# A change to a kernel

A Trainium2 kernel in raw Bass for eight cores. Each change is traced through the code before it is run; then its result is given, and at the end why.

## The inputs

From the reference program:

~~~python
kernel_name = 'mk_adaln_d1_jaxref_1024_b7b79e'
def setup_inputs(seed: int = 0):
    np.random.seed(seed)
    _w = jnp.asarray
    def _L0_attn_setup():
        import jax, jax.numpy as jnp
        import numpy as np
        HID = 1024
        HEADS = 16
        HEAD_DIM = HID // HEADS
        key = jax.random.key(seed)
        ks = jax.random.split(key, 6)
        N, S = (4, 4096)
        scale = 1.0 / np.sqrt(HID)
        return {'x': jax.random.normal(ks[0], (N, S, HID), dtype=jnp.float32), 'Wq': jax.random.normal(ks[1], (HID, HID), dtype=jnp.float32) * scale, 'Wk': jax.random.normal(ks[2], (HID, HID), dtype=jnp.float32) * scale, 'Wv': jax.random.normal(ks[3], (HID, HID), dtype=jnp.float32) * scale, 'Wo': jax.random.normal(ks[4], (HID, HID), dtype=jnp.float32) * scale, 'bo': jnp.zeros((HID,), dtype=jnp.float32)}
    _L0_attn_in = _L0_attn_setup()
    def _L0_ffn_setup():
        import jax, jax.numpy as jnp
        import numpy as np
        B, S, D, E, K = (4, 2048, 1024, 8, 2)
        EPS, W_THRES, TEMP = (0.0001, 0.1, 1.0)
        key = jax.random.key(seed)
        k1, k2, k3, k4, k5 = jax.random.split(key, 5)
        x = jax.random.normal(k1, (B, S, D), dtype=jnp.float32)
        gate_W = jax.random.normal(k2, (D, E), dtype=jnp.float32) * 0.02
        gate_b = jnp.zeros((E,), dtype=jnp.float32)
        expert_W = jax.random.normal(k3, (E, D, D), dtype=jnp.float32) * 0.02
        expert_b = jnp.zeros((E, D), dtype=jnp.float32)
        return {'x': x, 'gate_W': gate_W, 'gate_b': gate_b, 'expert_W': expert_W, 'expert_b': expert_b}
    _L0_ffn_in = _L0_ffn_setup()
    _L0_c = _w((lambda *s: np.random.randn(*s).astype(np.float32) * 0.05)(16, 1024))
    _L0_wmod = _w((lambda *s: np.random.randn(*s).astype(np.float32) * 0.05)(1024, 6 * 1024) * (1024 ** -0.5))
    _d = {
        "L0_attn_x": _L0_attn_in["x"],
        "L0_attn_Wq": _L0_attn_in["Wq"],
        "L0_attn_Wk": _L0_attn_in["Wk"],
        "L0_attn_Wv": _L0_attn_in["Wv"],
        "L0_attn_Wo": _L0_attn_in["Wo"],
        "L0_attn_bo": _L0_attn_in["bo"],
        "L0_ffn_gate_W": _L0_ffn_in["gate_W"],
        "L0_ffn_gate_b": _L0_ffn_in["gate_b"],
        "L0_ffn_expert_W": _L0_ffn_in["expert_W"],
        "L0_ffn_expert_b": _L0_ffn_in["expert_b"],
        "L0_c": _L0_c,
        "L0_wmod": _L0_wmod,
    }
    _x0 = _d["L0_attn_x"]
    _d["L0_attn_x"] = jax.random.normal(jax.random.fold_in(jax.random.key(seed), 1), (16, 2048, 1024), dtype=_x0.dtype)
    del _x0
    return _d
~~~

## The kernel

This version passes the check below. Parts that the changes do not touch are left out, as marked.

~~~python
import numpy as np
import concourse.bass as bass
import concourse.mybir as mybir
from concourse.bass_utils import run_bass_kernel_spmd
F32 = mybir.dt.float32
BF16 = mybir.dt.bfloat16
I32 = mybir.dt.int32
U8 = mybir.dt.uint8
AF = mybir.ActivationFunctionType
ALU = mybir.AluOpType
AX = mybir.AxisListType
HID = 1024
HEADS = 16
HD = 64
NCHUNK = 8
N_SEQ = 2
# ... lines 17 to 20 left out
SEQ = 2048
NT = SEQ // 128
NU = N_SEQ * NT
TRASH = 128
# ... lines 25 to 33 left out
NTH = [sum(1 for m, _ in ORDER[:i + 1] if m == n) for i, (n, _) in enumerate(ORDER)]
NI = len(ORDER)
C_TRI, C_M, C_J, C_J128, C_IOTA, C_P, C_TOK, C_RST, C_ONE, C_SEL, C_DIAG, C_END = np.cumsum(
    [0, 64, 16, NJ, NJ, 128, 1, NT, NEXP * NT, NEXP, HEADS, 128]).tolist()
LN = 8
X1 = 9
MID = 8
RT_D, RT_M, RT_WT, RT_POS, RT_E, RT_OH, RT = 4, 10, 31, 37, 42, 42, 77
# ... lines 42 to 49 stand in the diff
    nc = bass.Bass("TRN2", target_bir_lowering=False,
                   dynamic_dma_scratch_size=16384)
    def din(name, shape):
        return nc.dram_tensor(name, shape, F32, kind="ExternalInput").ap()
    dx = din("x", [N_SEQ * SEQ, HID])
    dwq = din("wq", [HID, HID])
    dwk = din("wk", [HID, HID])
    dwvt = din("wvt", [HID, HID])
# ... lines 58 to 64 left out
    dwmod = din("wmod", [HID, 6 * HID])
# ... lines 66 to 68 left out
    dout = [nc.dram_tensor(f"out{n}", [TRASH + SEQ, HID], F32, kind="ExternalOutput").ap()
            for n in range(N_SEQ)]
    h2scr = [nc.dram_tensor(f"h2scr{n}", [TRASH + SEQ, HID], BF16).ap() for n in range(N_SEQ)]
    modscr = nc.dram_tensor("modscr", [N_SEQ * 6, HID], BF16).ap()
    def wview(d):
        return d.rearrange("(k p) f -> p k f", p=128)
# ... lines 75 to 77 left out
    def at(name, shape, dtype, off):
        return nc.alloc_sbuf_tensor_at(name, shape, dtype, offset=START + off).ap()
    W16 = 16384
    EXP = at("EXP", [128, NEXP, W16], U8, 0)
    WK = at("WK", [128, NCHUNK, HID], BF16, 0)
    WQ = at("WQ", [128, NCHUNK, HID], BF16, W16)
    WVT = at("WVT", [128, NCHUNK, HID], BF16, 2 * W16)
    WVP = [at("WVP0", [128, NCHUNK, HID], BF16, 3 * W16),
           at("WVP1", [128, NCHUNK, HID], BF16, W16)]
# ... lines 87 to 100 stand in the diff
    ball8 = at("ball8", [NEXP, HID], BF16, SC + 26624)
# ... lines 102 to 107 stand in the diff
    t2 = at("t2", [128, HID], F32, RE + 8192)
# ... lines 109 to 121 stand in the diff
        size = int(np.prod(shape[1:])) * (2 if dtype == BF16 else 4)
        a = at(name, shape, dtype, top)
        top += -(-size // 32) * 32
        return a
    garep = place_at("garep", [128, HID], BF16)
    cb1rep = place_at("cb1rep", [128, HID], BF16)
    sbrep = place_at("sbrep", [128, HID], BF16)
# ... lines 129 to 134 stand in the diff
    gbrep = place_at("gbrep", [128, NEXP], F32)
    ctsb = place_at("ctsb", [128, NCHUNK, N_SEQ], F32)
    csil = place_at("csil", [128, NCHUNK, N_SEQ], BF16)
    lnst = [place_at(f"lnst{i}", [128, 16], F32) for i in range(3)]
    ffst = [place_at(f"ffst{i}", [128, 16], F32) for i in range(2)]
    bd8 = place_at("bd8", [128, 128], BF16)
    att = place_at("att", [16, 128], BF16)
    e16 = place_at("e16", [16, 64], F32)
    idx = [place_at(f"idx{n}", [128, NJ], I32) for n in range(N_SEQ)]
# ... lines 144 to 174 left out
    RTS = [Routing(0, 7 * W16), Routing(1, WO_AT)]
    psA = nc.alloc_psum_tensor("psA", [128, 1024], F32).ap()
    psB = nc.alloc_psum_tensor("psB", [128, 1024], F32).ap()
    psC = nc.alloc_psum_tensor("psC", [128, 1024], F32).ap()
    psT = nc.alloc_psum_tensor("psT", [128, 1024], BF16).ap()
    psG = nc.alloc_psum_tensor("psG", [128, 512], F32).ap()
# ... lines 181 to 186 stand in the diff
    d_id = sem("d_id")
    d_cst = sem("d_cst")
    d_cst2 = sem("d_cst2")
# ... lines 190 to 197 stand in the diff
    d_xb = [sem(f"d_xb{i}") for i in range(3)]
    d_xo = [sem(f"d_xo{i}") for i in range(4)]
# ... lines 200 to 204 left out
    d_gb = [sem(f"d_gb{n}") for n in range(N_SEQ)]
    d_hg = [sem(f"d_hg{i}") for i in range(NHG)]
    d_y = [sem(f"d_y{n}") for n in range(N_SEQ)]
# ... lines 208 to 215 stand in the diff
    t_fd = sem("t_fd")
    t_v = sem("t_v")
# ... lines 218 to 220 left out
    t_wt = sem("t_wt")
    t_tb = sem("t_tb")
# ... lines 223 to 228 stand in the diff
    v_rs = sem("v_rs")
    v_ln = sem("v_ln")
    v_mid = sem("v_mid")
    v_fd = sem("v_fd")
    v_x1 = sem("v_x1")
    v_rt = sem("v_rt")
    v_y = sem("v_y")
    s_sil = sem("s_sil")
# ... lines 237 to 244 stand in the diff
    s_T2 = sem("s_T2")
    s_gx = sem("s_gx")
    s_ht = sem("s_ht")
    def pe(t):
        def mod_first():
            def part(j, n, k, ps):
                for h in range(2):
                    m = t.matmul(halves(ps)[h],
                                 csil[:, k, n:n + 1].to_broadcast([128, 128]),
                                 WMB[j][:, k, 512 * h:512 * h + 512],
                                 start=(k == 0), stop=(k == NCHUNK - 1))
                if k == NCHUNK - 1:
                    m.then_inc(t_md, 1)
            t.wait_ge(s_sil, 1)
            for k in range(NCHUNK):
                t.wait_ge(s_wc, k + 1)
                part(0, 0, k, psA)
                part(0, 1, k, psB)
# ... lines 263 to 337 stand in the diff
            c, h = divmod(v, 2)
            ps = psAB[v % 2] if n == 0 else psC
            if v == 0:
# ... lines 341 to 347 stand in the diff
                t.wait_ge(v_fd, 16)
            else:
                t.wait_ge(s_v, NT + v)
            for k in range(NCHUNK):
                for q in range(2):
                    m = t.matmul(halves(ps)[q], WVP[n][:, k, 128 * c:128 * c + 128],
                                 H1T[n][:, k, 1024 * h + 512 * q:1024 * h + 512 * q + 512],
                                 start=(k == 0), stop=(k == NCHUNK - 1))
            m.then_inc(t_v, 1)
        def output(i):
            n, a = divmod(i, NT)
            ps = psAB[i % 2]
# ... lines 360 to 367 left out
            for m8 in range(NCHUNK):
                for h in range(2):
                    t.matmul(halves(ps)[h], SCR[:, a, m8, :], WO[:, m8, 512 * h:512 * h + 512],
                             start=(m8 == 0), stop=False)
            for h in range(2):
                m = t.matmul(halves(ps)[h], onesb[0:1, :], halves(borow)[h],
                             start=False, stop=True)
            m.then_inc(t_o, 1)
        def turn2(i):
            t.wait_ge(v_x1, X1 * (i + 1))
# ... lines 378 to 384 stand in the diff
            m.then_inc(t_T2, 1)
        def gate(i):
            n, u = divmod(i, NT)
            t.wait_ge(s_T2, i + 1)
            if u == 0:
                if n == 0:
                    t.wait_ge(v_mid, MID + 1)
                else:
                    t.wait_ge(s_v, NU)
# ... lines 394 to 426 left out
        def turn3(i):
            if i >= 2:
                t.wait_ge(s_ht, i - 1)
            elif i == 0:
                t.wait_ge(s_T2, NU)
# ... lines 432 to 436 left out
        def expert(i, pieces):
# ... lines 438 to 445 left out
            if i < 2:
                t.wait_ge(v_x1, X1 * NU)
# ... lines 448 to 450 left out
            for w in range(16):
                k, h = divmod(w, 2)
                t.matmul(halves(y)[h], hgT[i % 3][:, k, :], pieces[w][0],
                         start=(k == 0), stop=False)
                if ev is not None:
                    nxt.append(piece(ev, w))
            for h in range(2):
                m = t.matmul(halves(y)[h], eone[n][0:NEXP, j:j + 1].to_broadcast([NEXP, 128]),
                             halves(ball8)[h], start=False, stop=True)
# ... lines 460 to 493 stand in the diff
            if a < NU:
                output(a)
            if 2 <= a < NT + 2:
                values(1, a - 2)
            if 2 <= a < NU + 2:
# ... lines 499 to 520 left out
    def dve(v):
        def cc(a, n):
            return cst[:, a:a + n]
        def bc(ap, k, shape):
            return ap.unsqueeze(k).to_broadcast(shape)
        def mod_first():
# ... lines 527 to 536 stand in the diff
            v.tensor_scalar_add(ca1rep[1], psA, 1.0).then_inc(v_rep, 1)
# ... lines 538 to 551 stand in the diff
                v.wait_ge(v_rs, b + 1)
                v.scalar_tensor_tensor(mrow[0], mrow[1], 2.0, ps,
                                       ALU.mult, ALU.mult).then_inc(v_rs, 1)
                v.wait_ge(v_rs, b + 2)
                v.tensor_scalar_max(mrow[0], mrow[0], 0.25).then_inc(v_rs, 1)
# ... lines 557 to 564 stand in the diff
            if i >= 3:
                v.wait_ge(v_ln, LN * (i - 2))
            for h in range(2):
                v.bn_stats(c[:, 6 * h:6 * h + 6], halves(x)[h]).then_inc(v_ln, 1)
            v.wait_ge(v_ln, b + 2)
# ... lines 570 to 597 stand in the diff
            v.wait_ge(v_mid, b + 3)
            v.tensor_scalar(e16[:, 32:48], e16[:, 0:16], e16[:, 16:17], None,
                            ALU.subtract).then_inc(v_mid, 1)
            v.wait_ge(s_exp, n + 1)
            v.reduce_sum(e16[:, 17:18], e16[:, 32:48], axis=AX.X).then_inc(v_mid, 1)
            v.wait_ge(v_mid, b + 5)
            v.reciprocal(e16[:, 18:19], e16[:, 17:18]).then_inc(v_mid, 1)
            v.wait_ge(v_mid, b + 6)
            v.tensor_scalar(att.rearrange("p (l b) -> p l b", l=8),
                            bc(e16[:, 32:48], 1, [16, 8, 16]), e16[:, 18:19], None,
                            ALU.mult).then_inc(v_mid, 1)
        def block_diagonal(n):
# ... lines 610 to 622 stand in the diff
            x, c = xo[XO[i]], ffst[i % 2]
            v.wait_ge(t_o, i + 1)
# ... lines 625 to 627 left out
            if i == 0:
                v.wait_ge(t_sel, 2)
            else:
                v.wait_ge(v_x1, b)
            v.tensor_mul(t2, psAB[i % 2], garep).then_inc(v_x1, 1)
# ... lines 633 to 636 left out
            for h in range(2):
                v.bn_stats(c[:, 6 * h:6 * h + 6], halves(x)[h]).then_inc(v_x1, 1)
# ... lines 639 to 642 left out
            v.scalar_tensor_tensor(t2, x, c[:, 12:13], cb1rep,
                                   ALU.subtract, ALU.mult).then_inc(v_x1, 1)
# ... lines 645 to 650 left out
            v.scalar_tensor_tensor(h2b[i % 2], t2, c[:, 15:16], sbrep,
                                   ALU.mult, ALU.add).then_inc(v_x1, 1)
        U8 = [128, NT, NEXP]
        U88 = [128, NT, NEXP, NEXP]
        def choose(n):
# ... lines 656 to 659 left out
            if n == 0:
                v.wait_ge(d_cst2, 4 * 16)
                v.wait_ge(t_v, NU)
            else:
                v.wait_ge(t_o, NU)
# ... lines 665 to 676 left out
            v.tensor_tensor(r.B[1].rearrange("p (u g) -> p u g", u=NT),
                            r.B[1].rearrange("p (u g) -> p u g", u=NT),
                            bc(cc(C_TRI, 64), 1, [128, NT, 64]), ALU.mult).then_inc(v_rt, 1)
# ... lines 680 to 682 left out
            v.reduce_sum(r.K, A4, axis=AX.X).then_inc(v_rt, 1)
# ... lines 684 to 686 left out
            v.reduce_sum(r.m, r.P, axis=AX.X).then_inc(v_rt, 1)
# ... lines 688 to 690 left out
            v.tensor_tensor(r.P, r.P, bc(r.n, 2, U8), ALU.mult).then_inc(v_rt, 1)
# ... lines 692 to 694 left out
            v.tensor_tensor(r.P, r.P, r.M, ALU.mult).then_inc(v_rt, 1)
            v.wait_ge(v_rt, b + 15)
            v.reduce_sum(r.m, r.P, axis=AX.X).then_inc(v_rt, 1)
# ... lines 698 to 700 left out
            v.scalar_tensor_tensor(r.W, r.P, 0.5, bc(r.n, 2, U8),
                                   ALU.mult, ALU.mult).then_inc(v_rt, 1)
# ... lines 703 to 706 left out
            v.tensor_tensor(r.Q2, r.Q, bc(r.W, 1, [128, 2, NT, NEXP]),
                            ALU.mult).then_inc(v_rt, 1)
# ... lines 709 to 711 left out
        def place(n):
# ... lines 713 to 717 left out
            v.tensor_copy(r.T, psG[:, 256:384].rearrange("p (u e) -> p e u", u=NT)).then_inc(v_rt, 1)
            v.wait_ge(v_rt, b + 23)
            v.tensor_tensor_scan(r.I.rearrange("p e u -> p (e u)"), cc(C_RST, 128),
                                 r.T.rearrange("p e u -> p (e u)"), 0.0,
                                 ALU.mult, ALU.add).then_inc(v_rt, 1)
# ... lines 723 to 728 left out
            v.reduce_sum(cnt, r3, axis=AX.X).then_inc(v_rt, 1)
            v.wait_ge(v_rt, b + 27)
            v.tensor_tensor_scan(cum, cc(C_ONE, NEXP), cnt, 0.0, ALU.mult, ALU.add).then_inc(v_rt, 1)
# ... lines 732 to 734 left out
            v.scalar_tensor_tensor(r.I, bc(bas, 2, EM), 128.0, r.T,
                                   ALU.mult, ALU.add).then_inc(v_rt, 1)
# ... lines 737 to 740 left out
            v.tensor_tensor(r.Q2, r.Q, bc(r.R, 1, [128, 2, NT, NEXP]),
                            ALU.mult).then_inc(v_rt, 1)
# ... lines 743 to 749 left out
            v.tensor_scalar_add(r.pos, r.pos, 2.0 ** 23).then_inc(v_rt, 1)
            v.wait_ge(v_rt, b + 35)
            v.tensor_scalar(r.j, r.pos, -2.0 ** 23, 128.0, ALU.add,
                            ALU.mult).then_inc(v_rt, 1)
            v.wait_ge(v_rt, b + 36)
            v.tensor_tensor(r.pos, r.slot, r.j, ALU.subtract).then_inc(v_rt, 1)
            JE = [128, NJ, NEXP]
            je = r.B[0][:, 0:NJ * NEXP].rearrange("p (j e) -> p j e", j=NJ)
            v.tensor_tensor(je, bc(cum, 1, JE), bc(cc(C_J, NJ), 2, JE), ALU.is_le).then_inc(v_rt, 1)
            v.wait_ge(v_rt, b + 38)
            v.reduce_sum(r.E, je, axis=AX.X).then_inc(v_rt, 1)
            v.wait_ge(v_rt, b + 39)
            v.tensor_scalar_min(r.E, r.E, float(NEXP - 1)).then_inc(v_rt, 1)
            v.wait_ge(v_rt, b + 40)
            v.tensor_scalar(eone[n], r.E, cc(C_P, 1), None, ALU.is_equal).then_inc(v_rt, 1)
            v.tensor_scalar(eoff[n], r.E, 0.0, None, ALU.add).then_inc(v_rt, 1)
        def onehot(n, c):
# ... lines 767 to 779 left out
            v.tensor_tensor(rhs[:, :, 0, :], oj, bc(cc(C_TOK + u, 4), 2, AJ),
                            ALU.mult).then_inc(v_rt, 1)
            v.tensor_tensor(rhs[:, :, 1, :], oj, bc(r.wk[:, s], 2, AJ),
                            ALU.mult).then_inc(v_rt, 1)
# ... lines 784 to 786 left out
        def finish(n):
# ... lines 788 to 793 left out
            v.scalar_tensor_tensor(idx[n], r.E, cc(C_P, 1), tab[:, 0:NJ],
                                   ALU.mult, ALU.add).then_inc(v_rt, 1)
            v.tensor_copy(wsl[n], tab[:, NJ:2 * NJ]).then_inc(v_rt, 1)
        def combine(i):
# ... lines 798 to 806 left out
            elif i == 4:
                for k in range(2):
                    v.wait_ge(d_h2w[k], 16 * NT)
            elif i == 5:
                v.wait_ge(t_g, NU)
            v.scalar_tensor_tensor(ysb[i % NYS], psAB[i % 2], wsl[n][:, j:j + 1],
                                   gb2[n], ALU.mult, ALU.mult).then_inc(v_y, 1)
# ... lines 814 to 834 stand in the diff
            out_tile(i)
            if i == 17:
# ... lines 837 to 845 left out
        for i in range(NI):
# ... lines 847 to 852 left out
            elif i == 6:
                finish(1)
    def act(s):
        def mod_first():
            s.wait_ge(d_ct, 16)
            s.activation(csil, ctsb, AF.Silu).then_inc(s_sil, 1)
# ... lines 859 to 864 stand in the diff
            s.activation(c[:, 14:15], c[:, 13:14], AF.Sqrt).then_inc(s_ln, 1)
        def turned(i):
            n, u = divmod(i, NT)
# ... lines 868 to 880 stand in the diff
        def values(n, v):
            c, h = divmod(v, 2)
            ps = psAB[v % 2] if n == 0 else psC
# ... lines 884 to 886 left out
            for po in range(2):
                src = ps[64 * po:64 * po + 64, :].rearrange("p (sg m j) -> p j m sg", m=8, j=2)
# ... lines 889 to 896 left out
        def turned2(i):
# ... lines 898 to 900 left out
            else:
                s.wait_ge(d_modw, 64)
            s.activation(h2T.rearrange("p k t -> p (k t)"), psT, AF.Copy).then_inc(s_T2, 1)
        def gate_exps(n):
            s.wait_ge(v_rt, RT * n + RT_D)
            s.activation(RTS[n].P, RTS[n].P, AF.Exp).then_inc(s_gx, 1)
# ... lines 907 to 921 stand in the diff
                exps(1)
        for a in range(NU + 2):
# ... lines 924 to 927 left out
            if a < NU:
# ... lines 929 to 932 left out
        for i in range(NI):
            s.wait_ge(t_tr, i + 1)
            if i >= 3:
                s.wait_ge(t_y, i - 2)
# ... lines 937 to 948 stand in the diff
        def gather(i):
            n, j = ORDER[i]
# ... lines 951 to 961 left out
        def scatter(i):
# ... lines 963 to 966 left out
                    g.wait_ge(d_x1w[k], 16 * sum(b == k for b in XO[:NT * (n + 1)]))
            if NTH[i] > 1:
# ... lines 969 to 994 stand in the diff
        load_expert(5)
# ... lines 996 to 998 left out
        g.wait_ge(t_v, NU)
# ... lines 1000 to 1017 left out
    def sp(y):
        def ln_load(i):
            if i >= 3:
                y.wait_ge(v_ln, LN * (i - 3) + 5)
            y.dma_start(xb[i % 3], dx[128 * i:128 * i + 128, :]).then_inc(d_xb[i % 3], 16)
# ... lines 1023 to 1027 left out
        def out_load(i):
            b = XO[i]
            if XON[i] > 1:
# ... lines 1031 to 1038 stand in the diff
            y.wait_ge(v_x1, X1 * i + 2)
            y.dma_start(dout[n][r:r + 128, :], xo[XO[i]]).then_inc(d_x1w[XO[i]], 16)
        def h2_store(i):
            n, u = divmod(i, NT)
            r = TRASH + 128 * u
# ... lines 1044 to 1067 stand in the diff
                out_load(i + 3)
            elif XO_LATE <= i + 1 < NU:
                out_load(i + 1)
# ... lines 1071 to 1083 left out
        y.wait_ge(d_z, 64)
# ... lines 1085 to 1111 left out
        Wq.reshape(HID, HEADS, HD).transpose(0, 2, 1).reshape(HID, HID), dtype=f32)
    wk_p = np.ascontiguousarray(
        Wk.reshape(HID, HEADS, HD).transpose(0, 2, 1).reshape(HID, HID), dtype=f32)
    wvt_p = np.ascontiguousarray(
        Wv.T.reshape(HEADS, 8, 8, HID).transpose(1, 2, 0, 3).reshape(HID, HID), dtype=f32)
# ... lines 1117 to 1155 left out
~~~

## The check

Each version is built for the chip and then run in the instruction-level simulator with its race detector on. The run must end, and the outputs must be finite and agree with the reference within bounds. A version can fail by a data race, a semaphore race, a deadlock, NaN or inf, wrong values, a read of memory that it has not written, or a refusal by the build. The simulator fills memory that was never written with NaN and refuses most reads of bytes that still belong to an earlier tile.

## Change 1, to the kernel above

~~~diff
--- before.py
+++ after.py
@@ -42,8 +42,8 @@
 XO_LATE = 26
 XO = [i % (4 if i < XO_LATE else 2) for i in range(NU)]
 XON = [XO[:i + 1].count(b) for i, b in enumerate(XO)]
-ROW_AT = {8: 2, 13: 3, 19: 4, 22: 5}
-FOLD_AT = 24
+ROW2_AT = 9
+GA, GE = 4, 9
 def halves(ap):
     return ap[:, 0:512], ap[:, 512:1024]
 def build_program():
@@ -87,14 +87,13 @@
     H1T = [at(f"H1T{n}", [128, NCHUNK, SEQ], BF16, (4 + 2 * n) * W16) for n in range(N_SEQ)]
     WM = at("WM", [128, 2, NCHUNK, HID], F32, 4 * W16)
     WMB = [at("WMB0", [128, NCHUNK, HID], BF16, 3 * W16),
-           at("WMB1", [128, NCHUNK, HID], BF16, 2 * W16)]
+           at("WMB1", [128, NCHUNK, HID], BF16, W16)]
     SC = NEXP * W16
     SCR = at("SCR", [128, HEADS, 8, 128], BF16, SC)
-    xb = [at(f"xb{i}", [128, HID], F32, SC + 4096 * i) for i in range(3)]
-    t1 = at("t1", [128, HID], F32, SC + 12288)
-    hb = [at(f"hb{i}", [128, HID], BF16, SC + 16384 + 2048 * i) for i in range(2)]
-    ksb = [at(f"ksb{i}", [128, HID], BF16, SC + 20480 + 2048 * i) for i in range(2)]
-    qsb = [at(f"qsb{i}", [128, HID], BF16, SC + 24576 + 2048 * i) for i in range(2)]
+    HR = at("HR", [128, NT, HID], BF16, SC)
+    WM4 = [at(f"WM4{i}", [128, NCHUNK, HID], BF16, SC + W16 * i) for i in range(2)]
+    xb = [at(f"xb{i}", [128, HID], F32, 2 * W16 + 4096 * i) for i in range(3)]
+    t1 = at("t1", [128, HID], F32, 2 * W16 + 12288)
     hg = [at(f"hg{i}", [128, HID], BF16, SC + 2048 * i) for i in range(NHG)]
     hgT = [at(f"hgT{i}", [128, NCHUNK, 128], BF16, SC + 16384 + 2048 * i) for i in range(3)]
     gb2 = [at(f"gb2{n}", [128, HID], BF16, SC + 22528 + 2048 * n) for n in range(N_SEQ)]
@@ -102,6 +101,7 @@
     ysb = [at("ysb0", [128, HID], F32, SC + 28672)]
     WO_AT = SC + 2 * W16
     WO = at("WO", [128, NCHUNK, HID], BF16, WO_AT)
+    G = at("G", [128, NCHUNK, HID], BF16, WO_AT)
     RE = WO_AT + W16
     xo = ([at(f"xo{i}", [128, HID], F32, RE + 4096 * i) for i in range(2)]
           + [at(f"xo{i}", [128, HID], F32, 8192 + 4096 * (i - 2)) for i in (2, 3)])
@@ -109,13 +109,15 @@
     h2b = [at(f"h2b{i}", [128, HID], BF16, RE + 12288 + 2048 * i) for i in range(2)]
     h2T = at("h2T", [128, NCHUNK, 128], BF16, RE + 16384)
     ysb += [at(f"ysb{i}", [128, HID], F32, RE + 4096 * (i - 1)) for i in range(1, NYS)]
-    esb = at("esb", [128, 128], F32, RE + 8192)
-    mrow = [at(f"mrow{i}", [N_SEQ, HID], F32, RE + 4096 * i) for i in range(2)]
+    sarep = [at(f"sarep{n}", [128, HID], BF16, RE + 2048 * n) for n in range(N_SEQ)]
+    ca1rep = [at(f"ca1rep{n}", [128, HID], BF16, RE + 4096 + 2048 * n) for n in range(N_SEQ)]
+    mrow = [at(f"mrow{i}", [N_SEQ, HID], F32, RE + 8192 + 4096 * i) for i in range(2)]
     mrowb = at("mrowb", [N_SEQ, HID], BF16, RE + 16384)
-    sarep = [at("sarep0", [128, HID], BF16, SC + 28672), at("sarep1", [128, HID], BF16, RE + 12288)]
-    ca1rep = [at("ca1rep0", [128, HID], BF16, SC + 30720), at("ca1rep1", [128, HID], BF16, RE + 14336)]
-    zero = at("zero", [128, HID], F32, RE + 8192)
-    zerob = at("zerob", [128, HID], BF16, RE + 4096)
+    tsb = [at(f"tsb{i}", [128, 512], BF16, RE + 18432 + 1024 * i) for i in range(2)]
+    esb = at("esb", [128, 128], F32, RE + 20480)
+    nid = at("nid", [128, HID], BF16, RE + 22528)
+    zero = at("zero", [128, HID], F32, SC + 16384)
+    zerob = at("zerob", [128, HID], BF16, SC + 20480)
     top = RE + 18432
     def place_at(name, shape, dtype):
         nonlocal top
@@ -129,6 +131,7 @@
     borow = place_at("borow", [1, HID], BF16)
     cst = place_at("consts", [128, C_END], F32)
     id128 = place_at("id128", [128, 128], BF16)
+    idS = place_at("idS", [128, 128], BF16)
     trib = place_at("trib", [128, 128], BF16)
     onesb = place_at("onesb", [128, 128], BF16)
     gatew = place_at("gatew", [128, NCHUNK, NEXP], BF16)
@@ -181,6 +184,23 @@
     psAB = (psA, psB)
     psH = (psT, psC[:, 512:1024].bitcast(BF16))
     psL = (psG[:, 0:128], psC[:, 0:128])
+    psM = (psT.bitcast(F32), psC)
+    G_A = [(0, 0, 512, psA[:, 0:512], True), (0, 512, 1024, psA[:, 512:1024], True),
+           (1, 128, 640, psB[:, 0:512], True), (1, 640, 1024, psB[:, 512:896], False),
+           (7, 896, 1024, psB[:, 896:1024], True), (4, 512, 1024, psC[:, 0:512], True)]
+    G_B = [(2, 256, 768, psC[:, 512:1024], True), (2, 768, 1024, psG[:, 0:256], False),
+           (6, 768, 1024, psG[:, 256:512], True)]
+    G_C = [(3, 384, 896, psA[:, 0:512], True), (3, 896, 1024, psA[:, 512:640], False),
+           (5, 640, 1024, psA[:, 640:1024], True)]
+    BANK_A = [(psA[:, 0:512], 0), (psA[:, 512:1024], None), (psB[:, 0:512], 0),
+              (psB[:, 512:1024], 3), (psC[:, 0:512], 0)]
+    BANK_B = [(psC[:, 512:1024], 0), (psG, 2)]
+    BANK_C = [(psA[:, 0:512], 0), (psA[:, 512:1024], 1)]
+    OUT_A = [(0, 0, 1024, psA), (1, 128, 1024, psB[:, 0:896]),
+             (7, 896, 1024, psB[:, 896:1024]), (4, 512, 1024, psC[:, 0:512])]
+    OUT_B = [(2, 256, 768, psC[:, 512:1024]), (2, 768, 1024, psG[:, 0:256]),
+             (6, 768, 1024, psG[:, 256:512]), (3, 384, 1024, psA[:, 0:640]),
+             (5, 640, 1024, psA[:, 640:1024])]
     def sem(name):
         return nc.alloc_semaphore(name)
     d_ct = sem("d_ct")
@@ -190,8 +210,9 @@
     d_wm = [[sem(f"d_wm{j}{k}") for k in range(NCHUNK)] for j in range(2)]
     d_wmj = sem("d_wmj")
     d_modw = sem("d_modw")
-    d_wk = [sem(f"d_wk{k}") for k in range(NCHUNK)]
-    d_wq = [sem(f"d_wq{k}") for k in range(NCHUNK)]
+    d_wk = sem("d_wk")
+    d_wq = sem("d_wq")
+    d_wm4 = sem("d_wm4")
     d_wo = sem("d_wo")
     d_wvt = sem("d_wvt")
     d_z = sem("d_z")
@@ -208,8 +229,10 @@
     t_md = sem("t_md")
     t_row = sem("t_row")
     t_T = sem("t_T")
-    t_k = sem("t_k")
-    t_q = sem("t_q")
+    t_ga = sem("t_ga")
+    t_gb = sem("t_gb")
+    t_gt = sem("t_gt")
+    t_t = sem("t_t")
     t_e = sem("t_e")
     t_sel = sem("t_sel")
     t_att = sem("t_att")
@@ -223,6 +246,7 @@
     t_tr = sem("t_tr")
     t_y = sem("t_y")
     v_one = sem("v_one")
+    v_nid = sem("v_nid")
     v_wc = sem("v_wc")
     v_rep = sem("v_rep")
     v_row = sem("v_row")
@@ -237,8 +261,10 @@
     s_wc = sem("s_wc")
     s_ln = sem("s_ln")
     s_T = sem("s_T")
-    s_k = sem("s_k")
-    s_q = sem("s_q")
+    s_rep = sem("s_rep")
+    s_g = sem("s_g")
+    s_gt = sem("s_gt")
+    s_t = sem("s_t")
     s_exp = sem("s_exp")
     s_v = sem("s_v")
     s_x1 = sem("s_x1")
@@ -263,75 +289,150 @@
             for k in range(NCHUNK):
                 t.wait_ge(v_wc, k + 1)
                 part(1, 0, k, psC)
-            t.wait_ge(v_rep, 1)
+            t.wait_ge(s_rep, 1)
             for k in range(NCHUNK):
                 part(1, 1, k, psA)
         def mod_row(j):
-            t.wait_ge(d_wmj, 16 * (j - 1))
+            if j < 4:
+                t.wait_ge(d_wmj, 16 * (j - 1))
+            else:
+                t.wait_ge(d_wm4, 16 * (j - 3))
             if j == 2:
-                t.wait_ge(v_rep, 3)
-            else:
-                t.wait_ge(v_row, j - 2)
-            if j == 4:
-                t.wait_ge(v_mid, 8)
+                ps = (psC[0:N_SEQ, 512:1024], psG[0:N_SEQ, :])
+                t.wait_ge(v_rep, 2)
+            else:
+                ps = halves(psC[0:N_SEQ, :])
+                if j == 3:
+                    t.wait_ge(s_g, 2 * GE)
+                elif j == 4:
+                    t.wait_ge(s_t, 4 * NCHUNK)
+                else:
+                    t.wait_ge(v_mid, 2 * MID)
+            W = WMB[0] if j < 4 else WM4[j - 4]
             for k in range(NCHUNK):
                 for h in range(2):
-                    m = t.matmul(halves(psC)[h][0:N_SEQ, :], csil[:, k, :],
-                                 WMB[0][:, k, 512 * h:512 * h + 512],
+                    m = t.matmul(ps[h], csil[:, k, :], W[:, k, 512 * h:512 * h + 512],
                                  start=(k == 0), stop=(k == NCHUNK - 1))
             m.then_inc(t_row, 1)
         def turn(i):
+            n, u = divmod(i, NT)
             t.wait_ge(v_ln, LN * (i + 1))
             if i == 0:
                 t.wait_ge(d_id, 16)
+            elif i > NT and u % 2 == 1 and u // 2 < NCHUNK - 1:
+                t.wait_ge(s_gt, u // 2 + 1)
             else:
                 t.wait_ge(s_T, i)
             for k in range(NCHUNK):
                 m = t.transpose(psT[:, 128 * k:128 * k + 128],
-                                hb[i % 2][:, 128 * k:128 * k + 128], id128[:])
+                                HR[:, u, 128 * k:128 * k + 128], id128[:])
             m.then_inc(t_T, 1)
-        def project(i, W, loaded, ps, done):
+        def gram(u, banks, blocks):
+            if u == 0:
+                for ps, pos in banks:
+                    a = 512 if pos is None else 384 - 128 * pos
+                    t.matmul(ps, id128[:], nid[:, a:a + 512], start=True, stop=False)
+            for r, a, b, ps, last in blocks:
+                m = t.matmul(ps, HR[:, u, 128 * r:128 * r + 128], HR[:, u, a:b],
+                             start=False, stop=(u == NT - 1 and last))
+            return m
+        def gram_first(i):
             n, u = divmod(i, NT)
-            for k in range(NCHUNK):
-                if i == 0:
-                    t.wait_ge(loaded[k], 16)
-                for h in range(2):
-                    m = t.matmul(halves(ps)[h], H1T[n][:, k, 128 * u:128 * u + 128],
-                                 W[:, k, 512 * h:512 * h + 512],
-                                 start=(k == 0), stop=(k == NCHUNK - 1))
-            m.then_inc(done, 1)
-        def energy(i):
-            n, u = divmod(i, NT)
-            t.wait_ge(s_q, i + 1)
-            if i == NT:
-                t.wait_ge(v_mid, 1)
-            for b in range(8):
-                m = t.matmul(psG[:, 0:128], qsb[i % 2][:, 128 * b:128 * b + 128],
-                             ksb[i % 2][:, 128 * b:128 * b + 128],
-                             start=(u == 0 and b == 0), stop=(u == NT - 1 and b == 7))
+            t.wait_ge(v_ln, LN * (i + 1))
+            if i == 0:
+                t.wait_ge(v_nid, 3)
+                t.wait_ge(v_rep, 2)
+                t.wait_ge(s_rep, 2)
+            elif u == 0:
+                t.wait_ge(s_g, GE)
+            m = gram(u, BANK_A, G_A)
+            if u == NT - 1:
+                m.then_inc(t_ga, 1)
+        def gram_rest(n, c):
+            us = range(4 * c, 4 * c + 4)
+            if c == 0:
+                if n == 0:
+                    t.wait_ge(v_row, 1)
+                else:
+                    t.wait_ge(s_t, 2 * NCHUNK)
+                    t.wait_ge(v_mid, 1)
+            for u in us:
+                gram(u, BANK_B, G_B)
+            if c == 0:
+                t.wait_ge(s_g, GE * n + 1)
+            for u in us:
+                gram(u, BANK_C, G_C).then_inc(t_gb, 1)
+        def gram_turn(n, g):
+            i = NCHUNK - 2 - g
+            if g == 0:
+                t.wait_ge(s_g, GE * (n + 1))
+            if n == 0:
+                t.wait_ge(s_T, NT + 2 * g + 1)
+            elif g == 0:
+                t.wait_ge(v_mid, MID)
+            else:
+                t.wait_ge(s_gt, NCHUNK - 1 + g)
+            for j in range(i + 1, NCHUNK):
+                m = t.transpose(psT[:, 128 * (j - i - 1):128 * (j - i)],
+                                G[:, i, 128 * j:128 * j + 128], id128[:])
+            m.then_inc(t_gt, 1)
+        def gk(n, w):
+            i, h = NCHUNK - 1 - w // 2, w % 2
+            x = 2 * NCHUNK * n + w
+            ps = halves(psC)[1] if n == 0 else halves(psC)[w % 2]
+            if w == 0:
+                t.wait_ge(s_g, GE * (n + 1))
+                if n == 0:
+                    t.wait_ge(d_wk, 16)
+                else:
+                    t.wait_ge(v_row, 2)
+            elif n == 0:
+                t.wait_ge(s_t, w)
+            elif w >= 2:
+                t.wait_ge(s_t, x - 1)
+            if i < NCHUNK - 1 and h == 0:
+                t.wait_ge(s_gt, (NCHUNK - 1) * n + NCHUNK - 1 - i)
+            for j in range(NCHUNK):
+                t.matmul(ps, G[:, j, 128 * i:128 * i + 128], halves(WK[:, j, :])[h],
+                         start=(j == 0), stop=False)
+            t.matmul(ps, idS[:], halves(WK[:, i, :])[h], start=False, stop=True).then_inc(t_t, 1)
+        def energy(n, w):
+            i, h = NCHUNK - 1 - w // 2, w % 2
+            t.wait_ge(s_t, 2 * NCHUNK * n + w + 1)
+            if n == 0 and w == 0:
+                t.wait_ge(d_wq, 16)
+            for b in range(4):
+                c = 512 * h + 128 * b
+                m = t.matmul(psG[:, 0:128], WQ[:, i, c:c + 128],
+                             tsb[w % 2][:, 128 * b:128 * b + 128],
+                             start=(w == 0 and b == 0), stop=(w == 2 * NCHUNK - 1 and b == 3))
             m.then_inc(t_e, 1)
         def mid_sel(n):
-            t.wait_ge(v_row, 2 if n == 0 else 4)
-            if n:
-                t.wait_ge(v_fd, 8)
+            if n == 0:
+                t.wait_ge(s_T, NU)
+            else:
+                t.wait_ge(v_row, 3)
             t.wait_ge(v_mid, MID * n + 1)
-            t.matmul(psC[0:16, 0:128], cst[:, C_SEL:C_DIAG], esb[:],
+            t.matmul(psM[n][0:16, 0:128], cst[:, C_SEL:C_DIAG], esb[:],
                      start=True, stop=True).then_inc(t_sel, 1)
         def mid_att(n):
             t.wait_ge(v_mid, MID * n + 7)
-            t.matmul(psC[:, 0:128], att,
+            t.matmul(psM[n][:, 0:128], att,
                      id128[0:16, 0:16].unsqueeze(1).to_broadcast([16, 8, 16]),
                      start=True, stop=True).then_inc(t_att, 1)
         def fold(n, k):
+            ps = (psB, psC)[n]
             if k == 0:
-                t.wait_ge(v_mid, MID * n + 8)
+                t.wait_ge(v_mid, MID * (n + 1))
                 if n == 0:
                     t.wait_ge(d_wvt, 16)
+                    t.wait_ge(s_g, GE + 3)
+                else:
                     t.wait_ge(v_row, 4)
             else:
                 t.wait_ge(v_fd, 8 * n + k)
             for g in range(8):
-                m = t.matmul(psC[:, 128 * g:128 * g + 128],
+                m = t.matmul(ps[:, 128 * g:128 * g + 128],
                              WVT[:, g, 128 * k:128 * k + 128], bd8[:], start=True, stop=True)
             m.then_inc(t_fd, 1)
         def values(n, v):
@@ -341,7 +442,7 @@
                 t.wait_ge(v_fd, 8 * (n + 1))
             if n == 0:
                 if v < 2:
-                    t.wait_ge((s_k, s_q)[v], NU)
+                    t.wait_ge(s_g, 2 * GE)
                 else:
                     t.wait_ge(s_v, v - 1)
             elif v == 0:
@@ -378,7 +479,7 @@
             if i:
                 t.wait_ge(s_T2, i)
             else:
-                t.wait_ge(s_T, NU)
+                t.wait_ge(s_gt, 2 * (NCHUNK - 1))
             for k in range(NCHUNK):
                 m = t.transpose(psT[:, 128 * k:128 * k + 128],
                                 h2b[i % 2][:, 128 * k:128 * k + 128], id128[:])
@@ -460,34 +561,46 @@
             m.then_inc(t_y, 1)
             return ev, nxt
         mod_first()
-        turn(0)
-        for i in range(NU):
-            if i + 1 < NU:
-                turn(i + 1)
-            t.wait_ge(s_T, i + 1)
-            if i == 0:
-                t.wait_ge(v_rep, 4)
-            else:
-                t.wait_ge(s_k, i)
-            project(i, WK, d_wk, psA, t_k)
-            if i:
-                energy(i - 1)
-            project(i, WQ, d_wq, psB, t_q)
-            if i in ROW_AT:
-                mod_row(ROW_AT[i])
-            if i == NT + 1:
+        for i in range(NT):
+            turn(i)
+            gram_first(i)
+            if i == ROW2_AT:
+                mod_row(2)
+        for c in range(4):
+            gram_rest(0, c)
+        for w in range(NT):
+            turn(NT + w)
+            if w % 2 == 0 and w // 2 < NCHUNK - 1:
+                gram_turn(0, w // 2)
+            gk(0, w)
+            if w:
+                energy(0, w - 1)
+            gram_first(NT + w)
+        energy(0, NT - 1)
+        for c in range(4):
+            gram_rest(1, c)
+            if c == 1:
                 mid_sel(0)
-            if i == NT + 2:
-                mid_att(0)
-            if i >= FOLD_AT:
-                fold(0, i - FOLD_AT)
-        energy(NU - 1)
+        mid_att(0)
+        mod_row(3)
+        for w in range(NT):
+            if w % 2 == 0 and w // 2 < NCHUNK - 1:
+                gram_turn(1, w // 2)
+            gk(1, w)
+            if w:
+                energy(1, w - 1)
+            if w % 2:
+                fold(0, w // 2)
+        energy(1, NT - 1)
+        mod_row(4)
         for v in range(NT):
             values(0, v)
             if v == 1:
                 mid_sel(1)
             if v == 3:
                 mid_att(1)
+            if v == 4:
+                mod_row(5)
             if 5 <= v < 13:
                 fold(1, v - 5)
         for a in range(NU + 3):
@@ -527,10 +640,6 @@
             for k in range(NCHUNK):
                 v.wait_ge(d_wm[1][k], 16)
                 v.tensor_copy(WMB[1][:, k, :], WM[:, 1, k, :]).then_inc(v_wc, 1)
-            v.wait_ge(t_md, 1)
-            v.tensor_copy(sarep[0], psA).then_inc(v_rep, 1)
-            v.wait_ge(t_md, 2)
-            v.tensor_copy(sarep[1], psB).then_inc(v_rep, 1)
             v.wait_ge(t_md, 3)
             v.tensor_scalar_add(ca1rep[0], psC, 1.0).then_inc(v_rep, 1)
             v.wait_ge(t_md, 4)
@@ -538,14 +647,19 @@
         def mod_row(j):
             ps = psC[0:N_SEQ, :]
             v.wait_ge(t_row, j - 1)
-            if j > 2:
+            if j == 2:
+                for h, p in enumerate((psC[0:N_SEQ, 512:1024], psG[0:N_SEQ, :])):
+                    v.tensor_copy(halves(mrow[0])[h], p).then_inc(v_rs, 1)
+                v.wait_ge(v_rs, 2)
+                ps = mrow[0]
+            else:
                 v.wait_ge(d_modw, 16 * (j - 2))
             if j == 3:
                 v.tensor_copy(mrowb, ps).then_inc(v_row, 1)
             elif j == 4:
                 v.tensor_scalar_add(mrowb, ps, 1.0).then_inc(v_row, 1)
             else:
-                b = 0 if j == 2 else 3
+                b = 2 if j == 2 else 5
                 if j == 5:
                     v.wait_ge(v_row, 1)
                 v.tensor_scalar(mrow[1], ps, 0.0, 0.5, ALU.is_ge, ALU.subtract).then_inc(v_rs, 1)
@@ -557,8 +671,7 @@
                 v.wait_ge(v_rs, b + 3)
                 v.scalar_tensor_tensor(mrowb, mrow[1], 2.0, mrow[0],
                                        ALU.mult, ALU.mult).then_inc(v_row, 1)
-        def ln_tile(i):
-            n = i // NT
+        def ln_stats(i):
             b = LN * i
             x, c = xb[i % 3], lnst[i % 3]
             v.wait_ge(d_xb[i % 3], 16 * (i // 3 + 1))
@@ -570,28 +683,35 @@
             v.bn_aggr(c[:, 12:14], c[:, 0:12]).then_inc(v_ln, 1)
             v.wait_ge(v_ln, b + 3)
             v.tensor_scalar_add(c[:, 13:14], c[:, 13:14], EPS_LN).then_inc(v_ln, 1)
+        def ln_norm(i):
+            n, u = divmod(i, NT)
+            b = LN * i
+            x, c = xb[i % 3], lnst[i % 3]
             if i == 0:
-                v.wait_ge(v_rep, 4)
+                v.wait_ge(v_rep, 1)
             v.scalar_tensor_tensor(t1, x, c[:, 12:13], ca1rep[n],
                                    ALU.subtract, ALU.mult).then_inc(v_ln, 1)
             v.wait_ge(s_ln, i + 1)
             v.reciprocal(c[:, 15:16], c[:, 14:15]).then_inc(v_ln, 1)
             v.wait_ge(v_ln, b + 6)
-            if i >= 2:
-                v.wait_ge(t_T, i - 1)
-            v.scalar_tensor_tensor(hb[i % 2], t1, c[:, 15:16], sarep[n],
+            if u == 0:
+                v.wait_ge(s_rep, n + 1)
+            if i == 8:
+                v.wait_ge(d_z, 64)
+            if n:
+                v.wait_ge(t_gb, u + 1)
+            v.scalar_tensor_tensor(HR[:, u, :], t1, c[:, 15:16], sarep[n],
                                    ALU.mult, ALU.add).then_inc(v_ln, 2)
         def energies(n):
             b = MID * n
             v.wait_ge(t_e, NT * (n + 1))
             if n == 0:
                 v.wait_ge(d_cst, 16)
-                v.wait_ge(d_z, 64)
             else:
                 v.wait_ge(t_sel, 1)
             v.tensor_tensor(esb, psG[:, 0:128], cc(C_DIAG, 128), ALU.mult).then_inc(v_mid, 1)
             v.wait_ge(t_sel, n + 1)
-            v.reduce_sum(e16[:, 0:16], psC[0:16, 0:128].rearrange("p (d b) -> p b d", d=8),
+            v.reduce_sum(e16[:, 0:16], psM[n][0:16, 0:128].rearrange("p (d b) -> p b d", d=8),
                          axis=AX.X).then_inc(v_mid, 1)
             v.wait_ge(v_mid, b + 2)
             v.reduce_max(e16[:, 16:17], e16[:, 0:16], axis=AX.X).then_inc(v_mid, 1)
@@ -610,13 +730,13 @@
             v.wait_ge(t_att, n + 1)
             if n:
                 v.wait_ge(t_fd, 8)
-            v.tensor_tensor(bd8, psC[:, 0:128], cc(C_DIAG, 128), ALU.mult).then_inc(v_mid, 1)
+            v.tensor_tensor(bd8, psM[n][:, 0:128], cc(C_DIAG, 128), ALU.mult).then_inc(v_mid, 1)
         def folded(n, k):
             v.wait_ge(t_fd, 8 * n + k + 1)
             if n and k == 0:
-                v.wait_ge(t_q, NU)
+                v.wait_ge(t_e, 2 * NT)
             v.tensor_copy(WVP[n][:, k, :].rearrange("p (a d) -> p a d", a=HEADS),
-                          psC.rearrange("p (d a) -> p a d", a=HEADS)).then_inc(v_fd, 1)
+                          (psB, psC)[n].rearrange("p (d a) -> p a d", a=HEADS)).then_inc(v_fd, 1)
         def out_tile(i):
             n = i // NT
             b = X1 * i
@@ -814,21 +934,28 @@
         v.memset(onesb, 1.0).then_inc(v_one, 1)
         v.memset(zero, 0.0).then_inc(v_one, 1)
         v.memset(zerob, 0.0).then_inc(v_one, 1)
+        v.memset(nid, 0.0).then_inc(v_nid, 1)
+        v.wait_ge(d_id, 16)
+        v.tensor_scalar(idS, id128, float(SEQ), None, ALU.mult).then_inc(v_nid, 1)
+        v.wait_ge(v_nid, 1)
+        v.tensor_scalar(nid[:, 384:512], id128, -float(SEQ), None, ALU.mult).then_inc(v_nid, 1)
+        ln_stats(0)
         mod_first()
         for i in range(NU):
-            ln_tile(i)
-            if i - 3 in ROW_AT:
-                mod_row(ROW_AT[i - 3])
-            if i == NT + 3:
-                energies(0)
-            if i == NT + 5:
-                block_diagonal(0)
-            if i >= FOLD_AT + 3:
-                folded(0, i - FOLD_AT - 3)
-        for k in range(NU - FOLD_AT - 3, 8):
+            if i:
+                ln_stats(i)
+            ln_norm(i)
+            if i == ROW2_AT + 1:
+                mod_row(2)
+        energies(0)
+        block_diagonal(0)
+        mod_row(3)
+        for k in range(8):
             folded(0, k)
+        mod_row(4)
         energies(1)
         block_diagonal(1)
+        mod_row(5)
         for k in range(8):
             folded(1, k)
         for i in range(NU):
@@ -859,6 +986,9 @@
             for k in range(NCHUNK):
                 s.wait_ge(d_wm[0][k], 16)
                 s.activation(WMB[0][:, k, :], WM[:, 0, k, :], AF.Copy).then_inc(s_wc, 1)
+            for n in range(N_SEQ):
+                s.wait_ge(t_md, n + 1)
+                s.activation(sarep[n], psAB[n], AF.Copy).then_inc(s_rep, 1)
         def ln_std(i):
             c = lnst[i % 3]
             s.wait_ge(v_ln, LN * i + 4)
@@ -868,13 +998,30 @@
             s.wait_ge(t_T, i + 1)
             s.activation(H1T[n][:, :, 128 * u:128 * u + 128],
                          psT.rearrange("p (k t) -> p k t", k=NCHUNK), AF.Copy).then_inc(s_T, 1)
-        def keys_queries(i):
-            s.wait_ge(t_k, i + 1)
-            if i >= 2:
-                s.wait_ge(t_e, i - 1)
-            s.activation(ksb[i % 2], psA, AF.Copy).then_inc(s_k, 1)
-            s.wait_ge(t_q, i + 1)
-            s.activation(qsb[i % 2], psB, AF.Copy).then_inc(s_q, 1)
+        def gram_out(outs):
+            for r, a, b, ps in outs:
+                s.activation(G[:, r, a:b], ps, AF.Copy).then_inc(s_g, 1)
+        def gram_first_out(n):
+            s.wait_ge(t_ga, n + 1)
+            if n:
+                s.wait_ge(t_t, 2 * NCHUNK)
+            gram_out(OUT_A)
+        def gram_rest_out(n):
+            s.wait_ge(t_gb, NT * (n + 1))
+            gram_out(OUT_B)
+        def gram_turned(n, g):
+            i = NCHUNK - 2 - g
+            s.wait_ge(t_gt, (NCHUNK - 1) * n + g + 1)
+            s.activation(G[:, i + 1:NCHUNK, 128 * i:128 * i + 128],
+                         psT[:, 0:128 * (g + 1)].rearrange("p (j t) -> p j t", j=g + 1),
+                         AF.Copy).then_inc(s_gt, 1)
+        def gk(n, w):
+            x = 2 * NCHUNK * n + w
+            s.wait_ge(t_t, x + 1)
+            if x >= 2:
+                s.wait_ge(t_e, x - 1)
+            s.activation(tsb[w % 2], halves(psC)[1] if n == 0 else halves(psC)[w % 2],
+                         AF.Copy).then_inc(s_t, 1)
         def exps(n):
             s.wait_ge(v_mid, MID * n + 4)
             s.activation(e16[:, 32:48], e16[:, 32:48], AF.Exp, scale=0.125).then_inc(s_exp, 1)
@@ -907,15 +1054,26 @@
         mod_first()
         ln_std(0)
         ln_std(1)
-        turned(0)
         for i in range(NU):
             if i + 2 < NU:
                 ln_std(i + 2)
-            if i + 1 < NU:
-                turned(i + 1)
-            keys_queries(i)
-            if i == NT + 1:
-                exps(0)
+            if i == NT:
+                gram_rest_out(0)
+            turned(i)
+            w = i - NT
+            if w >= 0:
+                if w % 2 == 0 and w // 2 < NCHUNK - 1:
+                    gram_turned(0, w // 2)
+                gk(0, w)
+            if i == NT - 1:
+                gram_first_out(0)
+        gram_first_out(1)
+        exps(0)
+        gram_rest_out(1)
+        for w in range(NT):
+            if w % 2 == 0 and w // 2 < NCHUNK - 1:
+                gram_turned(1, w // 2)
+            gk(1, w)
         for v in range(NT):
             values(0, v)
             if v == 2:
@@ -937,12 +1095,6 @@
             s.activation(hgT[i % 3].rearrange("p k t -> p (k t)"), psH[i % 2],
                          AF.Copy).then_inc(s_ht, 1)
     def pool(g):
-        def mod_row(j):
-            g.dma_start(WMB[0], wview(dwmod[:, HID * j:HID * (j + 1)])).then_inc(d_wmj, 16)
-        def row_out(j):
-            g.wait_ge(v_row, j - 1)
-            g.dma_start(modscr.rearrange("(n j) f -> j n f", n=N_SEQ)[j],
-                        mrowb).then_inc(d_modw, 16)
         def load_expert(e, ks=slice(0, NCHUNK)):
             g.dma_start(EXP[:, e, :].bitcast(BF16).rearrange("p (k f) -> p k f", k=NCHUNK)[:, ks],
                         wview(dexp[e])[:, ks]).then_inc(d_ex[e], 16)
@@ -969,26 +1121,28 @@
                 g.wait_ge(d_y[n], 16 * (NTH[i] - 1))
             g.indirect_dma_start(dout[n], bass.IndirectOffsetOnAxis(idx[n][:, j:j + 1], 0),
                                  ysb[i % NYS], None, compute_op=ALU.add).then_inc(d_y[n], 16)
+        def mod_row(j, W, done):
+            g.dma_start(W, wview(dwmod[:, HID * j:HID * (j + 1)])).then_inc(done, 16)
         g.dma_start(id128, did).then_inc(d_id, 16)
-        for k in range(NCHUNK):
-            g.dma_start(WK[:, k, :], wview(dwk)[:, k, :]).then_inc(d_wk[k], 16)
-        for k in range(NCHUNK):
-            g.dma_start(WQ[:, k, :], wview(dwq)[:, k, :]).then_inc(d_wq[k], 16)
+        g.wait_ge(d_wm[1][5], 16)
+        g.dma_start(WK, wview(dwk)).then_inc(d_wk, 16)
         g.wait_ge(t_md, 2)
-        mod_row(2)
+        mod_row(2, WMB[0], d_wmj)
+        g.wait_ge(t_md, 4)
+        g.dma_start(WQ, wview(dwq)).then_inc(d_wq, 16)
         g.dma_start(trib, dtri).then_inc(d_cst2, 16)
         g.dma_start(gatew, wview(dgw)).then_inc(d_cst2, 16)
         g.dma_start(borow, dbo).then_inc(d_cst2, 16)
         g.dma_start(gbrep, dgbr).then_inc(d_cst2, 16)
+        g.wait_ge(t_row, 1)
+        mod_row(3, WMB[0], d_wmj)
+        g.wait_ge(v_ln, LN * NU)
+        g.dma_start(WVT, wview(dwvt)).then_inc(d_wvt, 16)
+        g.wait_ge(t_gb, 2 * NT)
+        mod_row(4, WM4[0], d_wm4)
+        mod_row(5, WM4[1], d_wm4)
+        g.wait_ge(t_t, 4 * NCHUNK)
         g.dma_start(WO, wview(dwo)).then_inc(d_wo, 16)
-        g.wait_ge(t_md, 4)
-        g.dma_start(WVT, wview(dwvt)).then_inc(d_wvt, 16)
-        for j in range(2, 6):
-            if j > 2:
-                g.wait_ge(t_row, j - 2)
-                mod_row(j)
-            row_out(j)
-        g.wait_ge(t_k, NU)
         load_expert(0, slice(0, 4))
         g.wait_ge(t_v, NT)
         load_expert(4)
@@ -1031,8 +1185,14 @@
                 y.wait_ge(v_x1, X1 * max(k for k in range(i) if XO[k] == b) + 7)
                 y.wait_ge(d_x1w[b], 16 * (XON[i] - 1))
             elif b >= 2:
-                y.wait_ge(t_k, NU)
+                y.wait_ge(t_t, 4 * NCHUNK)
+            elif i == 0:
+                y.wait_ge(v_ln, LN * NU)
             y.dma_start(xo[b], dx[128 * i:128 * i + 128, :]).then_inc(d_xo[b], 16)
+        def row_out(j):
+            y.wait_ge(v_row, j - 1)
+            y.dma_start(modscr.rearrange("(n j) f -> j n f", n=N_SEQ)[j],
+                        mrowb).then_inc(d_modw, 16)
         def x1_store(i):
             n, u = divmod(i, NT)
             r = TRASH + 128 * u
@@ -1044,24 +1204,31 @@
             y.wait_ge(v_x1, X1 * (i + 1))
             y.dma_start(h2scr[n][r:r + 128, :], h2b[i % 2]).then_inc(d_h2w[i % 2], 16)
         y.dma_start(ctsb, dct.rearrange("(k p) n -> p k n", p=128)).then_inc(d_ct, 16)
-        ln_load(0)
+        for i in range(3):
+            ln_load(i)
         for j in range(2):
             for k in range(NCHUNK):
                 y.dma_start(WM[:, j, k, :], dwmod[128 * k:128 * k + 128,
                                                   HID * j:HID * (j + 1)]).then_inc(d_wm[j][k], 16)
-        ln_load(1)
-        ln_load(2)
         y.dma_start(cst, dcst).then_inc(d_cst, 16)
-        y.wait_ge(v_one, 3)
-        for n in range(N_SEQ):
-            y.dma_start(dout[n][0:TRASH, :], zero).then_inc(d_z, 16)
-            y.dma_start(h2scr[n][0:TRASH, :], zerob).then_inc(d_z, 16)
         for i in range(3, NU):
             ln_load(i)
+            if i == 4:
+                y.wait_ge(v_one, 3)
+                for n in range(N_SEQ):
+                    y.dma_start(dout[n][0:TRASH, :], zero).then_inc(d_z, 16)
+                    y.dma_start(h2scr[n][0:TRASH, :], zerob).then_inc(d_z, 16)
+            if i == NT + 2:
+                row_out(2)
+        for i in range(2):
+            out_load(i)
+        row_out(3)
+        row_out(4)
+        out_load(2)
+        row_out(5)
         y.wait_ge(d_modw, 64)
+        y.wait_ge(t_sel, 2)
         reps(0)
-        for i in range(3):
-            out_load(i)
         for i in range(NU):
             x1_store(i)
             if i + 3 < XO_LATE:
~~~

### Trace

1. Hunks in order.
 - Constants: `ROW2_AT = 9`, `GA, GE = 4, 9`.
 - SBUF: WMB1 moves to W16 and xb/t1 to 2·W16. HR (32 KiB) and WM4[0..1] lie at SC; G at WO_AT. sarep, ca1rep and mrow lie in RE; tsb, esb and nid at RE+18432 and up; zero/zerob at SC+16384; idS is new.
 - PSUM tables G_*, BANK_*, OUT_* and psM.
 - Semaphores: single d_wk and d_wq; new d_wm4, t_ga, t_gb, t_gt, t_t, v_nid, s_rep, s_g, s_gt, s_t.
 - PE: a Gram scheme replaces project; energy, mid, fold and mod_row are retimed.
 - DVE: ln_tile is split, mod_row reordered. ACT: new evacuations. Pool: new load order with `mod_row(j, W, done)`. SP: row_out moves there.

2. RE overlap. `top = RE + 18432`, so garep is RE+18432..20480, cb1rep ..22528, sbrep ..24576. tsb, esb and nid sit on those three in turn. Can the reps land early? SP runs `y.wait_ge(t_sel, 2)` before `reps(0)`. mid_sel(1) needs v_mid 9, which needs t_e 32, so tsb and esb are finished; nid was last read in gram_rest(1), earlier on PE. The Trainium skill states that matmuls complete in program order. Closed.

3. First matmuls. t_md 1..4 are psA, psB, psC, psA. ACT drains psA to sarep[0] (s_rep 1) and PE waits `s_rep, 1` before reusing psA. WQ covers WMB1 at W16; Pool waits t_md 4. WMB0 is reloaded after t_md 2, then after t_row 1. Closed by those waits.

4. HR. Tiles 8..10 cover zero/zerob; `if i == 8: v.wait_ge(d_z, 64)` precedes the write. ln_norm(16) waits t_gb 1, ln_norm(31) t_gb 16, each after the chunk's BANK_B reads and that tile's BANK_C reads. Does that stall ACT? At i=16 ACT runs ln_std(18) before gram_rest_out(0). That needs ln_norm(17), hence t_gb 2, hence only s_g 1 from gram_first_out(0), already issued. No cycle.

5. Gram banks. Each bank is first fully written by the nid matmul with start=True, and later blocks use start=False, so the bits are set across all 512 columns. Diagonal offsets: pos 0 slices nid from 384, pos 3 from 0 (diagonal at 384, psB[896:1024], row 7), pos 2 from 128 (diagonal at 256, row 6), pos 1 from 256 (diagonal at 128, row 5 at psA[640]). All match. The -2048·I is restored by `idS`. OUT_A has 4 entries and OUT_B 5, so GE=9 is right. The values are sound.

6. psT sharing. For w=0: turn(16), s_T 17, gram_turn(0,0), s_gt 1, turn(17) waits s_gt 1. For w=15: u//2 = 7, so it waits s_T 31. gk i=6 needs s_gt 1, i=0 needs s_gt 7; n=1 adds 7. mid_sel(0) waits s_T 32, and gram_turn(1,0) waits v_mid 8 after block_diagonal(0). Closed.

7. gk and energy. ACT copy x waits t_e x-1; PE gk(0,w) waits s_t w; energy(w-1) follows gk(w). At w=2 the copy needs t_e 1, from energy(0,0), issued at w=1. gk(1,w) alternates psC halves and waits s_t 15+w, the copy of w-2. gk(1,0) waits v_row 2, covering DVE's read of mod_row(3). No cycle.

8. Middle order. gram_rest(1) c=0 needs s_g 10, which ACT does before `exps(0)`; mid_sel(0) runs at c=1, feeding v_mid 4 to exps. mid_att(0), v_mid 8, then mod_row(3) after s_g 18. fold(0) waits s_g 12, after psB's two outputs. folded(0) writes WVP0 over WMB0 only after DVE's t_row 2. WVP1 over WQ waits t_e 32. All advance.

9. mod_row counters. j=2: two copies give v_rs 2, b=2, then three increments to 5; j=5 uses b=5. mrowb reuse waits d_modw 16, 32, 48, each next row_out ordered through v_row. Closed.

10. Reuse after attention. xo[0..1] over sarep/ca1rep wait v_ln 256; xo[2..3] and expert 0 over WK wait t_t 32; WO over G waits t_t 32; WVT over xb/t1 waits v_ln 256. Closed.

11. WM4 against SCR. ACT values(0,v) appears to fill heads 2c and 2c+1; the exact destination lines are left out. On that layout WM4[1] covers heads 8..15, written from v=8, and PE reads it in mod_row(5) after v=4. WM4[0] is read before values(0,0). The overlap is staged; the unseen lines bear no fault here.

12. d_wm4. Pool issues, after `g.wait_ge(t_gb, 2 * NT)`, `mod_row(4, WM4[0], d_wm4)` and at once `mod_row(5, WM4[1], d_wm4)`. Each ends in `.then_inc(done, 16)` on the same semaphore, with no wait between. PE waits `t.wait_ge(d_wm4, 16 * (j - 3))`: 16 for j=4, 32 for j=5. Does 16 mean WM4[0] is there? A Pool DMA's 16 is sixteen separate +1 writes, one per SDMA engine. The Trainium skill's DMA page warns that two DMAs in flight sharing one semaphore can satisfy the first wait with the second's early completions, and asks for one semaphore per in-flight slot. With j=4 at 12 engines and j=5 at 4, the count is 16 while part of WM4[0] still holds HR rows.

13. Does some other edge order the two loads before PE's wait? PE also waits `s_t, 4 * NCHUNK` before mod_row(4), but s_t comes from ACT and says nothing of these DMAs. Both sit on Pool's queue, yet the DMA page says the same queue does not order completion. The wait of 32 for j=5 is a full total and is sound; the wait of 16 is not.

14. Comparison of some other shared DMA semaphores printed: d_wmj is serialised by t_row 1, d_z and d_cst2 are awaited at full totals, d_xb is paced by v_ln, d_modw by v_row. The replaced code gave each WK chunk its own d_wk[k] and paced every mod_row load with t_row. d_wm4 alone has a partial wait with two DMAs open.

15. Weighing. Bank, overlay and deadlock questions closed by counted waits. The one remaining fault is the PE wait of d_wm4 at 16, which increments of either load can meet; this is present on every schedule as an unordered pair of increments, whereas stale weights in mod_row(4) are only possible. The forecast is a semaphore race on d_wm4.

Verdict before the run: it fails with a semaphore race (chance of passing: 20 in 100).

### Result

The version deadlocked.

~~~text
DeadlockException: Deadlock detected!
simulate(): machine quiescent with 5 timeline(s) still parked — deadlock:
  Core 0: DVE waits for PE, PE waits for ACT, ACT waits for DVE.
  Core 0: DVE is stuck at I-9201 (EventSemaphore, just before kernel.py:703): t_gb (Sem169) is 0 and must be >= 1. PE I-577 (Matmult, kernel.py:336) would add 1, but comes 5 instructions after I-572, where PE is stuck; 31 more instructions would add to it.
  Core 0: PE is stuck at I-572 (EventSemaphore, just before kernel.py:334): s_g (Sem201) is 0 and must be >= 1. ACT I-10731 (Activation, kernel.py:1003) would add 1, but comes 5 instructions after I-10726, where ACT is stuck; 17 more instructions would add to it.
  Core 0: ACT is stuck at I-10726 (EventSemaphore, just before kernel.py:995): v_ln (Sem190) is 134 and must be >= 140. DVE I-9202 (TensorScalarPtr, kernel.py:703) would add 2, but comes 1 instruction after I-9201, where DVE is stuck; 105 more instructions would add to it.
  Core 0: PL is stuck at I-11525 (EventSemaphore, just before kernel.py:1140): v_ln (Sem190) is 134 and must be >= 256. DVE I-9202 (TensorScalarPtr, kernel.py:703) would add 2, but comes 1 instruction after I-9201, where DVE is stuck; 105 more instructions would add to it.
  Core 0: SP is stuck at I-12174 (EventSemaphore, just before kernel.py:1176): v_ln (Sem190) is 134 and must be >= 141. DVE I-9202 (TensorScalarPtr, kernel.py:703) would add 2, but comes 1 instruction after I-9201, where DVE is stuck; 105 more instructions would add to it.
~~~

## Trying a fix

DVE waits in ln_norm(16) for t_gb 1. PE waits in gram_rest(0, 0) for s_g 1. ACT waits for v_ln 140 = 8·17 + 4, so it stands in ln_std(17), not ln_std(18). The ACT loop issues ln_std(i + 2) at i = 15 before the `gram_first_out(0)` at the end of that iteration, while ln_stats(17) follows ln_norm(16) on DVE (v_ln 134). Step 4 missed this. `v.wait_ge(t_gb, u + 1)` closes the ring, but HR needs it. A repair must evacuate psA before ln_std(17), so the ACT order is the place. POOL and SP only follow v_ln. Steps 12 and 13 hold as a separate fault behind it: the partial wait on d_wm4 is sound once the second load is ordered after the first load's sixteen increments, which one Pool wait supplies.

~~~diff
--- before.py
+++ after.py
@@ -1056,4 +1056,6 @@
         ln_std(1)
         for i in range(NU):
+            if i == NT - 1:
+                gram_first_out(0)
             if i + 2 < NU:
                 ln_std(i + 2)
@@ -1066,6 +1068,4 @@
                     gram_turned(0, w // 2)
                 gk(0, w)
-            if i == NT - 1:
-                gram_first_out(0)
         gram_first_out(1)
         exps(0)
@@ -1141,4 +1141,5 @@
         g.wait_ge(t_gb, 2 * NT)
         mod_row(4, WM4[0], d_wm4)
+        g.wait_ge(d_wm4, 16)
         mod_row(5, WM4[1], d_wm4)
         g.wait_ge(t_t, 4 * NCHUNK)
~~~

t_ga 1 needs gram_first(15), which needs s_T 15 and s_ln 16, both issued before ACT's iteration 15. Then s_g 1 frees PE, t_gb 1 and 2 free DVE, and ln_std(17) and ln_std(18) follow. Counts do not change. The Pool wait depends only on the first load, and PE's 16 then means WM4[0] is whole. The risk is a fault in the later phases that the deadlock hid, such as SCR over WM4 in left-out lines. Chance of passing: 77 in 100.

The patched version passed the check.

The run confirms both changes together: the machine no longer parks, and no race is reported. The patched version was not run on a chip. Putting `gram_first_out(0)` before `ln_std(17)` cures the deadlock, but puts `turned(15)` behind the four copies. The Pool wait cures the partial wait and gives up the overlap of the two WM4 loads; one semaphore per load would keep it. Neither hunk was tested alone. The section above says that a repair must evacuate psA before `ln_std(17)`, which is too strict: running `ln_stats(17)` ahead of `ln_norm(16)` on DVE, with the v_ln counts redone, would also break this ring (inferred, not run).

## Why change 1 failed

An engine's queue is in order, so a wait placed ahead of an increment must not depend on that increment. Before the change `ln_tile` gated its reuse of `hb` on t_T, the transposes that read it, so no Gram result gated it.

For the second fault, where the increments that a wait counts are a DMA's, an increment that the wait did not count is safe only when it is ordered after the wait or after the increments that the wait counted. The replaced code had that order from t_row.

A chip is expected to hang too (inferred, not run): the Trainium skill's PSUM page gives ScalarE and VectorE strict FIFO queues and keeps matmuls in program order, and its hang page names unsatisfiable waits as a cause.

The trace in hindsight. Step 4 went wrong. It asked the right question but took the wrong trip: "At i=16 ACT runs ln_std(18) before gram_rest_out(0)", with s_g 1 "already issued". It never checked that ACT gets through i = 15. Step 15's statement that deadlock questions "closed by counted waits" is false for the same reason. So is its claim that the wait on `d_wm4` was the one remaining fault, and with it the forecast of a semaphore race: the run met the deadlock first. Step 14 is wrong that the replaced code paced every mod_row load with t_row: the load for j=2 waited for t_md 2, and only the later ones waited for t_row.

Steps 12 and 13 named a real second hazard: two loads open on `d_wm4` with a wait of 16. The patched version orders the second load after the first. The failing run stopped before those loads, since Pool was parked earlier, and the patched version has the Pool wait, so whether the detector would report the hazard is not shown.

To carry over. When a change makes one engine's stage wait on a result that another engine evacuates, walk every wait that stands ahead of the evacuation in the evacuating engine's queue, the trip that holds the evacuation included. Check that none of them, a lookahead wait (here for tile i + 2) included, needs the stage being gated or anything queued behind it.
